# A change to a kernel

A Trainium2 kernel in raw Bass. Each change is traced through the code before it is run; then its result is given, and at the end why.

## The inputs

From the reference program:

~~~python
kernel_name = 'mk_seq_preln_d2_jaxref_r8_a6b657'
~~~

The reference program's inputs, by name, type and shape:

~~~text
L0_attn_x: float32 [32, 256, 128]
L0_attn_qkv_w: float32 [128, 384]
L0_attn_qkv_b: float32 [384]
L0_attn_proj_w: float32 [128, 128]
L0_attn_proj_b: float32 [128]
L0_ffn_Wp1: float32 [128, 128]
L0_ffn_bp1: float32 [128]
L0_ffn_Wp2: float32 [128, 8]
L0_ffn_bp2: float32 [8]
L0_ffn_W1: float32 [8, 128, 256]
L0_ffn_b1: float32 [8, 256]
L0_ffn_W2: float32 [8, 256, 128]
L0_ffn_b2: float32 [8, 128]
L0_ffn_Wo: float32 [128, 128]
L0_ffn_bo: float32 [128]
L1_attn_time_decay: float32 [128]
L1_attn_time_mix_k: float32 [128]
L1_attn_time_mix_v: float32 [128]
L1_attn_time_mix_r: float32 [128]
L1_attn_Wk: float32 [128, 128]
L1_attn_Wv: float32 [128, 128]
L1_attn_Wr: float32 [128, 128]
L1_attn_Wo: float32 [128, 128]
L1_ffn_router_ln_scale: float32 [128]
L1_ffn_router_ln_bias: float32 [128]
L1_ffn_router_w: float32 [8, 128]
L1_ffn_router_b: float32 [8]
L1_ffn_expert_ln_scale: float32 [8, 128]
L1_ffn_expert_ln_bias: float32 [8, 128]
L1_ffn_w1: float32 [8, 512, 128]
L1_ffn_b1: float32 [8, 512]
L1_ffn_w2: float32 [8, 128, 512]
L1_ffn_b2: float32 [8, 128]
~~~

## The kernel

This version passes the check below. Parts that the changes do not touch are left out, as marked.

~~~python
from contextlib import ExitStack
import concourse.bass as bass
from concourse import mybir
from concourse.alu_op_type import AluOpType as ALU
ACT = mybir.ActivationFunctionType
AX = mybir.AxisListType
F32 = mybir.dt.float32
BF16 = mybir.dt.bfloat16
I32 = mybir.dt.int32
U32 = mybir.dt.uint32
P = 128
N_BATCH, SEQ, C = 32, 256, 128
TOKENS = N_BATCH * SEQ
TPG = 4
GT = TPG * P
# ... lines 16 to 18 left out
TILES = TOKENS // P
HEADS = 16
HD = C // HEADS
# ... lines 22 to 40 left out
ROW = C + 1
# ... lines 42 to 49 left out
class Chip:
# ... lines 51 to 53 left out
    def sb(self, ctx, name, shape, dt):
        return ctx.enter_context(self.nc.sbuf_tensor(self.phase + name, shape, dt))
    def ps(self, ctx, name, shape, dt=F32):
        return ctx.enter_context(self.nc.psum_tensor(self.phase + name, shape, dt))
    def sem(self, ctx, name):
        return ctx.enter_context(self.nc.semaphore(name))
    def dram(self, name, shape, dt):
        return self.nc.dram_tensor(name, shape, dt, kind="Internal").ap()
def rows(v):
    return bass.AP(tensor=v.tensor, offset=v.offset, ap=[[0, P]] + [list(x) for x in v.ap])
def column(v):
    return v.rearrange("(p a) -> p a", a=1)
def wait(eng, sem, count):
    if isinstance(count, int):
# ... lines 68 to 72 left out
def wait_apart(eng, always, sem, count):
    if isinstance(count, int):
        eng.wait_ge(sem, count)
        return
    held = eng.to_reg(count)
    eng.wait_ge(always, 1)
    eng.wait_ge(sem, held)
    eng.free_register(held)
# ... lines 81 to 96 left out
def attention(nc, chip, X, ident, x_in, qkv_w, qkv_b, proj_w, proj_b):
    qscale = float(HD) ** -0.5
    with ExitStack() as ctx:
        def sb(name, shape, dt=F32):
            return chip.sb(ctx, name, shape, dt)
        Wqkv, Wproj = sb("Wqkv", [P, 3 * C]), sb("Wproj", [P, C])
        Wqk = sb("Wqk", [P, 2, C])
        qb, qbs, kb = sb("qb", [P, 1]), sb("qbs", [P, 1]), sb("kb", [P, 1])
        vb, pb = sb("vb", [P, C]), sb("pb", [P, C])
        QP, KP = sb("QP", [P, BUFS, 2, PAIRS, GT], BF16), sb("KP", [P, BUFS, PAIRS, GT], BF16)
        V = sb("V", [P, BUFS, TPG, HEADS, VW])
        Xs, XN = sb("Xs", [P, TPG, C]), sb("XN", [P, TPG, C])
        stat, mv = sb("stat", [P, TPG, 6]), sb("mv", [P, TPG, 2])
# ... lines 110 to 122 left out
        CD = chip.dram("shift_rows", [GROUPS, C_ROWS, HEADS, GT], BF16)
# ... lines 124 to 127 left out
        def sem(name):
            return chip.sem(ctx, "a_" + name)
# ... lines 130 to 154 left out
        def last(r, ahead):
            return r + ahead >= GROUPS
        block = ctx.enter_context(nc.Block())
        @block.sync
        def _(sp):
            xv = x_in.rearrange("b (t p) c -> p (b t) c", p=P)
            def load_x(n):
                a, b = X_CHUNKS[n]
                sp.dma_start(X[:, a * TPG:b * TPG, :], xv[:, a * TPG:b * TPG, :]).then_inc(x_chunk[n], 16)
            load_x(0)
            for dst, src in ((Wqkv[:, :], qkv_w), (Wproj[:, :], proj_w), (vb[:, :], rows(qkv_b[2 * C:3 * C])),
                             (pb[:, :], rows(proj_b))):
                sp.dma_start(dst, src).then_inc(weights_in, 16)
            for n, dst in enumerate((qb, kb)):
                for half in range(2):
                    src = qkv_b[n * C:(n + 1) * C].rearrange("(j i d a) -> i d j a", i=2, d=HD, a=1)[half]
                    sp.dma_start(dst[half * HALF:(half + 1) * HALF, :], src, allow_slow_non_contiguous=True).then_inc(weights_in, 16)
            load_x(1)
            load_x(2)
            def store(g):
                sp.wait_ge(parts_ready, (g + 1) * 2)
                for part, d in ((QS, QD), (KS, KD)):
                    sp.dma_start(d[bass.ds(g, 1)].rearrange("g s i d j t -> (i d j) (g s) t"), part[:, :, :])\
                        .then_inc(parts_stored, 16)
            def pack(g, buf):
                sp.wait_ge(parts_stored, (g + 1) * 32)
                for half in range(2):
                    at = HALF * half
                    for n, run_ in enumerate(RUNS):
                        q_parts = QD[bass.ds(g, 1), 0:run_, half].rearrange("g s d j t -> (g s) d (j t)")
                        k_part = KD[bass.ds(g, 1), n, half].rearrange("g d j t -> g d (j t)")\
# ... lines 186 to 191 left out
            def shift_out(g):
                sp.wait_ge(ct_out, g + 1)
                sp.dma_start(CD[bass.ds(g, 1)].rearrange("g r h t -> (g r h) t"), CT[:, :]).then_inc(ct_stored, 16)
            def shift_in(g, buf):
                sp.wait_ge(ct_stored, (g + 1) * 16)
                for half in range(2):
                    src = CD[bass.ds(g, 1)].rearrange("g r (j i) t -> i (g r) j t", i=2)[half]
                    at = HALF * half + K_ROWS
                    sp.dma_start(QP[at:at + C_ROWS, buf, half], src).then_inc(shifted, 16)
# ... lines 201 to 226 left out
        def _(pool):
            nc.gpsimd.memset(V[:, :, :, :, HD:VW], 1.0).then_inc(ones_set, 1)
            def norm(g, chunk=None):
                if chunk is not None:
                    wait_apart(pool, ones_set, x_chunk[chunk], 16)
                if not (isinstance(g, int) and g == 0):
                    wait_apart(pool, ones_set, xn_done, g * TPG)
                nc.gpsimd.tensor_copy(Xs[:, :, :], X[:, bass.ds(g * TPG, TPG), :]).then_inc(xs_copied, 1)
                wait_apart(pool, ones_set, xs_copied, g + 1)
                nc.gpsimd.tensor_tensor(X[:, bass.ds(g * TPG, TPG), :], Xs[:, :, :],
                                        pb[:, :].unsqueeze(1).to_broadcast([P, TPG, C]), ALU.add).then_inc(x_biased, 1)
# ... lines 238 to 245 left out
            def split(g):
                for n, (full, f, rem, part) in enumerate(((q_out, qf, qr, QS), (k_out, kf, kr, KS))):
                    base = g * 4 + 2 * n
                    wait_apart(pool, ones_set, full, (g + 1) * 2)
                    nc.gpsimd.tensor_tensor(rem[:, :], f[:, :], part[:, 0, :], ALU.subtract).then_inc(splits, 1)
                    wait_apart(pool, ones_set, splits, base + 1)
                    nc.gpsimd.tensor_copy(part[:, 1, :], rem[:, :]).then_inc(splits, 1)
                    wait_apart(pool, ones_set, splits, base + 2)
                    nc.gpsimd.tensor_tensor(part[:, 2, :], rem[:, :], part[:, 1, :], ALU.subtract)\
                        .then_inc(parts_ready, 1)
# ... lines 256 to 270 left out
            split(0)
            norm(1, 1)
            split(1)
            norm(2, 1)
            split_max(0, 0)
            split(2)
            def step(g, r):
# ... lines 278 to 281 left out
                if not last(r, 3):
                    split(g + 3)
            run(step, pool)
        @block.scalar
        def _(act):
# ... lines 287 to 289 left out
            for n in range(2):
                nc.scalar.copy(Wqk[:, n, :].rearrange("p (i d j) -> p i d j", i=2, d=HD),
                               Wqkv[:, n * C:(n + 1) * C].rearrange("p (j i d) -> p i d j", i=2, d=HD))\
                    .then_inc(wqk_set, 1)
            def xnt(g):
                act.wait_ge(xnt_full, g + 1)
                act.wait_ge(v_full, g)
                nc.scalar.copy(XNT[:, :], MB[:, :]).then_inc(xnt_out, 1)
            def q_k(g, full, f, part, out, bias, scale):
                act.wait_ge(full, g + 1)
# ... lines 300 to 308 left out
            def ct(g):
                act.wait_ge(ct_full, g + 1)
                act.wait_ge(ct_stored, g * 16)
                nc.scalar.copy(CT[:, :], MB[0:C_ROWS * HEADS, :]).then_inc(ct_out, 1)
            def ot(g):
                act.wait_ge(ot_full, g + 1)
                act.wait_ge(proj_full, g)
                nc.scalar.copy(OT[:, :], MB[:, :]).then_inc(ot_out, 1)
            def exps(g, u, r):
                act.wait_ge(score_full, g * UNITS + (u + 1))
                if u % QUAD == 0 and not (isinstance(g, int) and g * UNITS + u < PRB):
                    act.wait_ge(pv_full, g * QUADS + ((u - PRB) // QUAD + 1))
                nc.scalar.activation(PR[:, u % PRB, :], SC[(r * UNITS + u) % SCB][:, :], ACT.Exp).then_inc(exp_out, 1)
            def sums(g, f):
                act.wait_ge(pv_full, g * QUADS + 2 * (f + 1))
                if not (isinstance(g, int) and g * FILLS + f < 2):
                    act.wait_ge(pvt_full, g * FILLS + (f - 1))
                nc.scalar.copy(PVS[:, f % 2, :], PV[f % 2][:, :]).then_inc(pv_out, 1)
# ... lines 327 to 354 left out
        def _(dve):
            nc.vector.memset(QP[:, 0].rearrange("p i j t -> p (i j t)").bitcast(F32), 0.0).then_inc(zeros_set, 1)
            def norm_stats(g, t):
                if t == 0:
                    dve.wait_ge(xs_copied, g + 1)
                    dve.wait_ge(xn_done, g * TPG)
                nc.vector.bn_stats(stat[:, t, :], Xs[:, t, :]).then_inc(stats, 1)
                wait_apart(dve, ones_set, stats, g * TPG + (t + 1))
                nc.vector.bn_aggr(mv[:, t, :], stat[:, t, :]).then_inc(aggr, 1)
            def normed(g):
                dve.wait_ge(newton, (g + 1) * (NEWTON_OPS + 2))
                if not (isinstance(g, int) and g == 0):
# ... lines 367 to 370 left out
            def values(g, buf):
                if not (isinstance(g, int) and g < BUFS):
# ... lines 373 to 378 left out
            def row_max(g, w, buf):
                t, j = divmod(w, PAIRS)
                dve.wait_ge(max_full, g * MAXU + (w + 1))
                if w == 0 and not (isinstance(g, int) and g < BUFS):
                    dve.wait_ge(shift, (g - BUFS + 1) * 4)
                nc.vector.tensor_reduce(MX[:, buf, t, 2 * j:2 * j + 2], PM[w % 2][:, :].rearrange("p (h m) -> p h m", h=2),
                                        AX.X, ALU.max).then_inc(max_out, 1)
            def heads(g, f):
# ... lines 387 to 390 left out
                if f == 0 and not (isinstance(g, int) and g == 0):
# ... lines 392 to 398 left out
            def residual(g):
                dve.wait_ge(proj_full, g + 1)
                xg = X[:, bass.ds(g * TPG, TPG), :]
# ... lines 402 to 405 left out
            for t in range(TPG):
                norm_stats(0, t)
# ... lines 408 to 411 left out
            for t in range(TPG):
                norm_stats(1, t)
            normed(1)
            for w in range(MAXU):
# ... lines 416 to 418 left out
                if w == 24:
                    for t in range(TPG):
                        norm_stats(2, t)
# ... lines 422 to 424 left out
            def step(g, r):
                for u in range(UNITS):
# ... lines 427 to 433 left out
                    if u in (0, 1, 2, 4) and not last(r, 3):
                        norm_stats(g + 3, (0, 1, 2, 4).index(u))
# ... lines 436 to 447 left out
        def _(pe):
# ... lines 449 to 461 left out
            def v(g, free, count):
                wait(pe, free, count)
                for t in range(TPG):
                    mm = nc.tensor.matmul(MB[:, tile_cols(t)], XNT[:, tile_cols(t)], Wqkv[:, 2 * C:3 * C],
                                          start=True, stop=True)
                mm.then_inc(v_full, 1)
            def max_scores(g, w, buf):
# ... lines 469 to 472 left out
                if not (isinstance(g, int) and g * MAXU + w < 2):
# ... lines 474 to 478 left out
            def scores(g, u, r):
# ... lines 480 to 483 left out
                if not (isinstance(g, int) and g * UNITS + u < SCB):
# ... lines 485 to 490 left out
            def pv(g, n, buf):
# ... lines 492 to 495 left out
                if n % 2 == 0 and not (isinstance(g, int) and g * FILLS + n // 2 < 2):
# ... lines 497 to 600 left out
def prepare(nc, chip, X, ident, chosen, W1T, W2T, B1, t):
# ... lines 602 to 605 left out
    with ExitStack() as ctx:
        def sb(name, shape, dt=F32):
            return chip.sb(ctx, name, shape, dt)
        Wp1, Wp2, b1c, b2r = sb("Wp1", [C, C]), sb("Wp2", [C, EB]), sb("bp1c", [C, 1]), sb("bp2r", [P, EB])
        L, LN = sb("L", [N_BATCH, C]), sb("LN", [N_BATCH, C])
        LT, NT = sb("LT", [C, N_BATCH]), sb("NT", [C, N_BATCH])
        stat, mv, var = sb("nstat", [N_BATCH, 6]), sb("nmv", [N_BATCH, 2]), sb("nvar", [N_BATCH, 1])
        ny, ntmp = sb("nny", [N_BATCH, NEWTON + 1, 1]), sb("nntmp", [N_BATCH, 2 * NEWTON, 1])
        logits, best, index = sb("logits", [N_BATCH, EB]), sb("best", [N_BATCH, 8]), sb("index", [N_BATCH, 8], U32)
        last_rows = chip.dram("last_rows", [N_BATCH, C], F32)
        PT, PN = (chip.ps(ctx, n, [P, GT]) for n in ("npt", "npn"))
        (w_in, rows_out, rows_in, chain, newton, t_full, t_out, n_full, n_out, l_full, found, stored) = (
            chip.sem(ctx, "n_" + n) for n in ("w_in rows_out rows_in chain newton t_full t_out n_full n_out l_full "
                                              "found stored").split())
# ... lines 620 to 624 left out
        (e_in, c_full, c_out, a_full, a_out, a_scaled, b_full, b_out, bias_full, bias_out) = (
            chip.sem(ctx, "f_" + n) for n in "e_in c_full c_out a_full a_out a_scaled b_full b_out bias_full bias_out".split())
# ... lines 627 to 629 left out
        def _(sp):
            for dst, src in ((Wp1[:, :], Wp1d), (Wp2[:, :], Wp2d), (b1c[:, :], column(bp1)), (b2r[:, :], rows(bp2))):
                sp.dma_start(dst, src).then_inc(w_in, 16)
            sp.dma_start(last_rows.rearrange("(a b) c -> a b c", a=1), X[P - 1:P, TPB - 1::TPB, :]).then_inc(rows_out, 16)
            sp.wait_ge(rows_out, 16)
            sp.dma_start(L[:, :], last_rows).then_inc(rows_in, 16)
            for dst, src in ((lrow[:, 0, :], t["L1_ffn_expert_ln_scale"]), (lrow[:, 1, :], t["L1_ffn_expert_ln_bias"]),
                             (brow[:, :], t["L1_ffn_b1"])):
                sp.dma_start(dst, src).then_inc(e_in, 16)
# ... lines 639 to 645 left out
        def _(dve):
            dve.wait_ge(w_in, 64)
            dve.wait_ge(rows_in, 16)
            nc.vector.bn_stats(stat[:, :], L[:, :]).then_inc(chain, 1)
            dve.wait_ge(chain, 1)
            nc.vector.bn_aggr(mv[:, :], stat[:, :]).then_inc(chain, 1)
            dve.wait_ge(chain, 2)
            nc.vector.tensor_scalar(var[:, :], mv[:, 1:2], LN_EPS, None, ALU.add).then_inc(chain, 1)
            dve.wait_ge(chain, 3)
# ... lines 655 to 657 left out
            newton_rsqrt(nc.vector, w_in, newton, 1, ny, var[:, :], ntmp)
            nc.vector.tensor_scalar(LN[:, :], L[:, :], mv[:, 0:1], ny[:, NEWTON, 0:1], ALU.subtract, ALU.mult)\
                .then_inc(chain, 1)
# ... lines 661 to 663 left out
            nc.vector.tensor_tensor(logits[:, :], PT[0:N_BATCH, 0:EB], b2r[0:N_BATCH, :], ALU.add).then_inc(chain, 1)
            dve.wait_ge(chain, 5)
            nc.vector.max(best[:, :], logits[:, :]).then_inc(chain, 1)
            dve.wait_ge(chain, 6)
# ... lines 668 to 684 left out
        def _(act):
            act.wait_ge(w_in, 64)
            act.wait_ge(n_full, 1)
            nc.scalar.activation(NT[:, :], PN[:, 0:N_BATCH], ACT.Gelu, bias=b1c[:, 0:1]).then_inc(n_out, 1)
            for e in range(E):
                act.wait_ge(b_full, e + 1)
                nc.scalar.copy(W2T[:, e, :], PB[e % 2][:, :]).then_inc(b_out, 1)
        @block.tensor
        def _(pe):
            pe.wait_ge(w_in, 64)
            pe.wait_ge(chain, 4)
# ... lines 696 to 727 left out
def mixers(nc, chip, X, ident, chosen, sorted_rows, next_rows, second_less_first, t):
# ... lines 729 to 732 left out
    LAST = 6
    with ExitStack() as ctx:
        def sb(name, shape, dt=F32):
            return chip.sb(ctx, name, shape, dt)
        W1e, W2e = sb("W1e", [P, 2, BPG, F]), sb("W2e", [P, 2, BPG, FT, C])
        biases, Be = sb("biases", [P, E, NB]), sb("Be", [P, 2, BPG, NB])
        brow = sb("brow", [E, NB, P])
        sel = sb("sel", [1, N_BATCH], U32)
        Wo, bo, one_row = sb("Wo", [P, C]), sb("bo", [1, C]), sb("one_row", [1, P])
        Wraw, WT = sb("Wraw", [P, 3, C]), sb("WT", [P, 3, C])
        tmv, tmr, dec, decb = sb("tmv", [P, 1]), sb("tmr", [P, 1]), sb("dec", [P, 1]), sb("decb", [P, SEQ])
        zero = sb("zero", [P, SEQ])
        rw, rwT, rwS = sb("rw", [ER, C]), sb("rwT", [P, ER]), sb("rwS", [P, ER])
# ... lines 746 to 751 stand in the diff
        EQ, EQ2, M = sb("EQ", [P, TPG, ER]), sb("EQ2", [P, TOP, TPG, ER]), sb("M", [P, TOP, TPG, ER])
        M12 = sb("M12", [P, TPG, ER], BF16)
        top, which = sb("top", [P, TOP, TPG]), sb("which", [P, TOP, TPG])
        revi, rev = sb("revi", [P, ER], I32), sb("rev", [P, ER])
        starti = sb("starti", [P, ER], I32)
        tri, ones = sb("tri", [P, P]), sb("ones", [P, P])
        trib, onesb = sb("trib", [P, P], BF16), sb("onesb", [P, P], BF16)
        keep = sb("keep", [P, ER, TPG + 1])
        D1, SX = sb("D1", [P, ER, TPG + 1]), sb("SX", [P, ER, TPG + 1])
        SL, slot = sb("SL", [P, TPG, ER]), sb("slot", [P, TOP, TPG])
        SI = sb("SI", [P, 2, TOP, TPG], U32)
        HT, RT, YT, VT, ZT = (sb(n, [P, GT]) for n in ("HT", "RT", "YT", "VT", "ZT"))
        G = sb("G", [P, BPG, FT, SEQ])
        ST = sb("ST", [P, BPG, SEQ + 1])
        WM = sb("WM", [P, 2, 2, C])
        rest = sb("rest", [P, 2])
        TH, MM = sb("TH", [P, TPG, C]), sb("MM", [P, TPG, C])
        stat = [sb(f"bst{n}", [P, TPG, 6]) for n in range(3)]
        mv = [sb(f"bmv{n}", [P, TPG, 2]) for n in range(3)]
        var, ny, ntmp = sb("bva", [P, 3 * TPG]), sb("bny", [P, NEWTON + 1, 3 * TPG]), sb("bnt", [P, 2 * NEWTON, 3 * TPG])
        PT, PR_, PO, PVV, PG, PQ = (chip.ps(ctx, n, [P, GT]) for n in ("bpt", "bpr", "bpo", "bpv", "bpg", "bpq"))
        PH = [chip.ps(ctx, f"bph{n}", [P, GT]) for n in range(BPG)]
        def sem(name):
            return chip.sem(ctx, "b_" + name)
        (w_in, sel_in, zero_set, act_set, dve_set, pe_set, w_exp) = (
            sem(n) for n in ("w_in", "sel_in", "zero_set", "act_set", "dve_set", "pe_set", "w_exp"))
        stats = [sem(f"stats{n}") for n in range(3)]
        aggr = [sem(f"aggr{n}") for n in range(3)]
        var_set = [sem(f"var{n}") for n in range(3)]
        newton, tables, consts, mix_set = (sem(n) for n in ("newton", "tables", "consts", "mix_set"))
# ... lines 782 to 791 stand in the diff
        def tiles(m, g):
            return m[:, bass.ds(g * TPG, TPG), :]
        def tiles1(m, g):
            return m[:, bass.ds(g * TPG, TPG)]
        def run(step, eng):
            first, turns = LAST + 2, (GROUPS - 1 - (LAST + 2)) // 2
            for k in range(first):
                step(k, k)
            with eng.Fori(0, turns) as i:
                for r in range(2):
                    step(i * 2 + (first + r), first + r)
            for k in range(first + 2 * turns, GROUPS + LAST):
                step(k, k)
        def at(r, d):
            return 0 <= r - d < GROUPS
        block = ctx.enter_context(nc.Block())
        @block.sync
        def _(sp):
# ... lines 810 to 818 left out
            for dst, src in loads:
                sp.dma_start(dst, src).then_inc(w_in, 16)
# ... lines 821 to 823 left out
            def experts(g, r):
                for b in range(BPG):
                    e = sp.value_load(sel[0:1, bass.ds(g * BPG + b, 1)], min_val=0, max_val=E - 1)
                    sp.dma_start(W1e[:, r % 2, b, :], t["L0_ffn_W1"][bass.ds(e, 1)].rearrange("e k f -> k (e f)"))\
                        .then_inc(w_exp, 16)
                    sp.dma_start(W2e[:, r % 2, b, :, :], t["L0_ffn_W2"][bass.ds(e, 1)].rearrange(
                        "e (n p) h -> p (e n) h", n=FT)).then_inc(w_exp, 16)
                    sp.dma_start(Be[:, r % 2, b, :], biases[:, bass.ds(e, 1), :].rearrange("p e n -> p (e n)"))\
# ... lines 832 to 840 left out
            sp.wait_ge(scattered, 16 * SHARE * GROUPS)
        @block.gpsimd
        def _(pool):
            pool.wait_ge(w_in, 16 * (N_IN - 1))
# ... lines 845 to 855 left out
            def rsqrts(k, r):
                norms = [n for n in range(3) if at(r, 2 * n)]
                for n in norms:
                    g = k - 2 * n
                    wait_apart(pool, w_in, aggr[n], (g + 1) * TPG)
                    if not (isinstance(g, int) and g == 0):
                        wait_apart(pool, w_in, applied[n], g * TPG)
                    slope, least = (1.0, LN_EPS) if n < 2 else (1.0 + LN2_EPS, LN_EPS * LN2_EPS)
                    nc.gpsimd.tensor_scalar(var[:, n * TPG:(n + 1) * TPG], mv[n][:, :, 1], slope, least,
                                            ALU.mult, ALU.add).then_inc(var_set[n], 1)
                for n in norms:
                    wait_apart(pool, w_in, var_set[n], k - 2 * n + 1)
                part = slice(norms[0] * TPG, (norms[-1] + 1) * TPG)
                nc.gpsimd.tensor_scalar(ny[:, 0, part].bitcast(I32), var[:, part].bitcast(I32), -0.5, RSQRT_SEED,
                                        ALU.mult, ALU.add).then_inc(newton, 1)
                wait_apart(pool, w_in, newton, k * (NEWTON_OPS + 1) + 1)
                newton_rsqrt(nc.gpsimd, w_in, newton, k * (NEWTON_OPS + 1) + 1, ny[:, :, part], var[:, part],
# ... lines 873 to 878 stand in the diff
                    wait_apart(pool, w_in, placed, (g + 1) * 6)
                    wait_apart(pool, w_in, goals_in, g + 1)
                    wait_apart(pool, w_in, z_copied, (g + 1) * TOP)
                    if not (isinstance(g, int) and g == 0):
                        wait_apart(pool, w_in, scattered, g * (16 * SHARE))
                for i in tiles_:
                    for n in range(TOP):
                        nc.gpsimd.indirect_dma_start(out=sorted_rows, out_offset=bass.IndirectOffsetOnAxis(
                            ap=SI[:, r % 2, n, i:i + 1], axis=0), in_=ZX[:, r % 2, n, i, :], in_offset=None)\
                            .then_inc(scattered, 16)
            pool.wait_ge(dve_set, 14)
            def step(k, r):
                if at(r, 6):
                    scatter(k - 6, r - 6, range(TPG // 2))
# ... lines 893 to 896 left out
                if at(r, 0):
                    add_norm(k)
            run(step, pool)
        @block.scalar
        def _(act):
            act.wait_ge(w_in, 16 * (N_IN - 1))
            nc.scalar.activation(dec[:, :], dec[:, :], ACT.Exp).then_inc(act_set, 1)
            act.wait_ge(act_set, 1)
            nc.scalar.activation(dec[:, :], dec[:, :], ACT.Exp, scale=-1.0).then_inc(act_set, 1)
            act.wait_ge(act_set, 2)
            act.wait_ge(zero_set, 1)
            nc.scalar.activation(decb[:, :], zero[:, :], ACT.Identity, bias=dec[:, 0:1]).then_inc(act_set, 1)
            def turned(g, full, out, dst, used, per):
                act.wait_ge(full, g + 1)
# ... lines 911 to 916 stand in the diff
                if b == 0 and not (isinstance(g, int) and g == 0):
                    act.wait_ge(r_full, g)
                for n in range(FT):
                    nc.scalar.activation(G[:, b, n, :], PH[b][:, n * SEQ:(n + 1) * SEQ], ACT.Gelu,
                                         bias=Be[:, r % 2, b, n:n + 1]).then_inc(g_out, 1)
            def reasoned(g, r):
                act.wait_ge(r_full, g + 1)
                if not (isinstance(g, int) and g == 0):
                    act.wait_ge(o_full, g)
                for b in range(BPG):
                    nc.scalar.activation(RT[:, b * SEQ:(b + 1) * SEQ], PR_[:, b * SEQ:(b + 1) * SEQ], ACT.Identity,
                                         bias=Be[:, r % 2, b, FT:NB]).then_inc(r_out, 1)
            def values(g):
                act.wait_ge(v_full, g + 1)
                if not (isinstance(g, int) and g == 0):
                    act.wait_ge(o2_full, g)
                nc.scalar.copy(VT[:, :], PVV[:, :]).then_inc(v_out, 1)
            def gate(g):
                act.wait_ge(gate_full, g + 1)
                if not (isinstance(g, int) and g == 0):
                    act.wait_ge(gated, g)
                nc.scalar.activation(TH[:, :, :], PG[:, :].rearrange("p (t c) -> p t c", t=TPG), ACT.Tanh, scale=0.5)\
                    .then_inc(gate_out, 1)
            def copies(g, r):
                act.wait_ge(applied[2], (g + 1) * TPG)
                if not (isinstance(g, int) and g < 2):
                    act.wait_ge(scattered, (g - 1) * (16 * SHARE))
                for n in range(TOP):
                    nc.scalar.copy(ZX[:, r % 2, n, :, 0:C], ZN[:, :, :]).then_inc(z_copied, 1)
            def step(k, r):
# ... lines 947 to 952 stand in the diff
                    turned(k - 3, yt_full, yt_out, YT, gate_full, 1)
                if at(r, 1):
                    gelus(k - 1, 0, r - 1)
                    gelus(k - 1, 1, r - 1)
                if at(r, 5):
                    turned(k - 5, zt_full, zt_out, ZT, lg_full, 1)
# ... lines 959 to 964 stand in the diff
            dve.wait_ge(w_in, 16 * (N_IN - 1))
            dve.wait_ge(pe_set, 1)
            nc.vector.tensor_copy(biases[:, :, :].rearrange("p e n -> p n e"),
                                  PT[:, 0:NB * E].rearrange("p (n e) -> p n e", n=NB)).then_inc(dve_set, 1)
            dve.wait_ge(pe_set, 2)
            nc.vector.tensor_copy(WT[:, :, :], PO[:, 0:3 * C].rearrange("p (n c) -> p n c", n=3)).then_inc(dve_set, 1)
            for n, m in enumerate((tmv, tmr)):
                nc.vector.tensor_scalar(rest[:, n:n + 1], m[:, :], -1.0, 1.0, ALU.mult, ALU.add).then_inc(mix_set, 1)
            dve.wait_ge(mix_set, 2)
            dve.wait_ge(dve_set, 2)
            for n, m in enumerate((tmv, tmr)):
                nc.vector.tensor_scalar(WM[:, n, 0, :], WT[:, n, :], m[:, 0:1], None, ALU.mult).then_inc(mix_set, 1)
                nc.vector.tensor_scalar(WM[:, n, 1, :], WT[:, n, :], rest[:, n:n + 1], None, ALU.mult).then_inc(mix_set, 1)
            nc.vector.memset(one_row[:, :], 1.0).then_inc(dve_set, 1)
            nc.vector.memset(ST[:, :, 0:1], 0.0).then_inc(dve_set, 1)
            dve.wait_ge(pe_set, 3)
            nc.vector.tensor_copy(rwT[:, :], PG[:, 0:ER]).then_inc(dve_set, 1)
            nc.vector.tensor_scalar(rwS[:, :], PG[:, 0:ER], rls[:, 0:1], None, ALU.mult).then_inc(dve_set, 1)
            nc.vector.tensor_scalar(rlbb[:, :], ident[:, :], 0.0, rlb[:, 0:1], ALU.mult, ALU.add).then_inc(dve_set, 1)
            dve.wait_ge(pe_set, 4)
            nc.vector.tensor_tensor(rbias[:, :], PQ[:, 0:ER], rbr[:, :], ALU.add).then_inc(dve_set, 1)
            dve.wait_ge(consts, 7)
            nc.vector.tensor_copy(rev[:, :], revi[:, :]).then_inc(dve_set, 1)
            nc.vector.tensor_copy(SX[:, :, TPG], starti[:, :]).then_inc(dve_set, 1)
            nc.vector.tensor_copy(trib[:, :], tri[:, :]).then_inc(dve_set, 1)
            nc.vector.tensor_copy(onesb[:, :], ones[:, :]).then_inc(dve_set, 1)
            nc.vector.memset(keep[:, :, 0:1], 0.0).then_inc(dve_set, 1)
# ... lines 992 to 1007 stand in the diff
                    if n == 2:
                        dve.wait_ge(z_copied, g * TOP)
# ... lines 1010 to 1016 stand in the diff
                dve.wait_ge(yt_out, g + 1)
                if not (isinstance(g, int) and g == 0):
                    dve.wait_ge(gate_full, g)
                for b in range(BPG):
                    nc.vector.tensor_tensor_scan(ST[:, b, 1:SEQ + 1], decb[:, :], YT[:, b * SEQ:(b + 1) * SEQ], 0.0,
                                                 ALU.mult, ALU.add).then_inc(scanned, 1)
# ... lines 1023 to 1029 stand in the diff
                dve.wait_ge(gate_out, g + 1)
                dve.wait_ge(o2_full, g + 1)
                nc.vector.scalar_tensor_tensor(out=MM[:, :, :], in0=TH[:, :, :], scalar=1.0,
# ... lines 1033 to 1039 stand in the diff
                return x.unsqueeze(2).to_broadcast([P, TPG, ER])
            def over_t(x):
                return x.unsqueeze(1).to_broadcast([P, TPG, ER])
            def best_two(g, r):
                done = [0]
                def link(ins):
                    done[0] += 1
                    ins.then_inc(chain, 1)
                    dve.wait_ge(chain, g * 12 + done[0])
                dve.wait_ge(lg_full, g + 1)
                nc.vector.tensor_tensor(L1[:, :, :], PT[:, 0:TPG * ER].rearrange("p (t e) -> p t e", t=TPG),
                                        over_t(rbias[:, :]), ALU.add).then_inc(lg_out, 1)
                dve.wait_ge(lg_out, g + 1)
                for n, l in enumerate((L1, L2)):
                    link(nc.vector.tensor_reduce(top[:, n, :], l[:, :, :], AX.X, ALU.max))
                    link(nc.vector.tensor_tensor(EQ[:, :, :], l[:, :, :], over_e(top[:, n, :]), ALU.is_equal))
                    link(nc.vector.tensor_tensor(EQ[:, :, :], EQ[:, :, :], over_t(rev[:, :]), ALU.mult))
                    link(nc.vector.tensor_reduce(which[:, n, :], EQ[:, :, :], AX.X, ALU.max))
# ... lines 1058 to 1061 left out
                if not (isinstance(g, int) and g == 0):
                    dve.wait_ge(ranks_full, g)
                nc.vector.tensor_tensor(M12[:, :, :], M[:, 0, :, :], M[:, 1, :, :], ALU.add).then_inc(masked, 1)
                link(nc.vector.tensor_tensor(tiles1(second_less_first, g), top[:, 1, :], top[:, 0, :], ALU.subtract))
                if not (isinstance(g, int) and g < 2):
                    dve.wait_ge(scattered, (g - 1) * (16 * SHARE))
                nc.vector.tensor_copy(ZX[:, r % 2, :, :, C].bitcast(I32), goal[:, :, bass.ds(g * TPG, TPG)])\
                    .then_inc(goals_in, 1)
            def places(g, r):
                done = [0]
                def link(ins):
                    done[0] += 1
                    ins.then_inc(placed, 1)
                    dve.wait_ge(placed, g * 6 + done[0])
                nc.vector.tensor_copy(D1[:, :, 0], SX[:, :, TPG]).then_inc(run_in, 1)
                dve.wait_ge(ranks_full, g + 1)
                link(nc.vector.tensor_copy(D1[:, :, 1:], PVV[:, TPG * ER:2 * TPG * ER].rearrange(
                    "p (t e) -> p e t", t=TPG)))
                dve.wait_ge(run_in, g + 1)
                link(nc.vector.tensor_tensor_scan(SX[:, :, :].rearrange("p e t -> p (e t)"),
                                                  keep[:, :, :].rearrange("p e t -> p (e t)"),
                                                  D1[:, :, :].rearrange("p e t -> p (e t)"), 0.0, ALU.mult, ALU.add))
                link(nc.vector.tensor_tensor(SL[:, :, :], PVV[:, 0:TPG * ER].rearrange("p (t e) -> p t e", t=TPG),
                                             SX[:, :, 0:TPG].rearrange("p e t -> p t e"), ALU.add))
                link(nc.vector.tensor_tensor(EQ2[:, :, :, :], M[:, :, :, :],
                                             SL[:, :, :].unsqueeze(1).to_broadcast([P, TOP, TPG, ER]), ALU.mult))
                link(nc.vector.tensor_reduce(slot[:, :, :], EQ2[:, :, :, :], AX.X, ALU.add))
                if not (isinstance(g, int) and g < 2):
                    dve.wait_ge(scattered, (g - 1) * (16 * SHARE))
# ... lines 1091 to 1103 stand in the diff
                    best_two(k - 5, r - 5)
# ... lines 1105 to 1115 stand in the diff
        def _(pe):
            wait(pe, w_in, 16 * (N_IN - 1))
            for n in range(NB):
                mm = nc.tensor.transpose(PT[:, n * E:(n + 1) * E], brow[:, n, :], ident[0:E, 0:E])
            mm.then_inc(pe_set, 1)
            for n in range(3):
                mm = nc.tensor.transpose(PO[:, tile_cols(n)], Wraw[:, n, :], ident[:, :])
            mm.then_inc(pe_set, 1)
            nc.tensor.transpose(PG[:, 0:ER], rw[:, :], ident[0:ER, 0:ER]).then_inc(pe_set, 1)
            wait(pe, dve_set, 7)
            nc.tensor.matmul(PQ[:, 0:ER], rlbb[:, :], rwT[:, :], start=True, stop=True).then_inc(pe_set, 1)
            wait(pe, dve_set, 14)
            wait(pe, mix_set, 6)
            def turn(src, ready, full, g, free, count):
                wait(pe, ready, (g + 1) * TPG)
                wait(pe, free, count)
                for n in range(TPG):
                    mm = nc.tensor.transpose(PT[:, tile_cols(n)], src[:, n, :], ident[:, :])
                mm.then_inc(full, 1)
            def first_product(g, r):
                wait(pe, ht_out, g + 1)
                wait(pe, w_exp, (g + 1) * (3 * 16 * BPG))
                if not (isinstance(g, int) and g == 0):
# ... lines 1139 to 1144 left out
            def second_product(g, r):
                wait(pe, g_out, (g + 1) * BPG * FT)
                if not (isinstance(g, int) and g == 0):
# ... lines 1148 to 1153 left out
            def by_rows(bank, src, w, full):
                for n in range(TPG):
                    mm = nc.tensor.matmul(bank[:, tile_cols(n)], src[:, tile_cols(n)], w, start=True, stop=True)
                mm.then_inc(full, 1)
            def ffn_out(g):
                wait(pe, r_out, (g + 1) * BPG)
                if not (isinstance(g, int) and g == 0):
                    wait(pe, x_ffn, g)
                for n in range(TPG):
                    nc.tensor.matmul(PO[:, tile_cols(n)], RT[:, tile_cols(n)], Wo[:, :], start=True, stop=False)
                    mm = nc.tensor.matmul(PO[:, tile_cols(n)], one_row[:, :], bo[:, :], start=False, stop=True)
                mm.then_inc(o_full, 1)
            def ranks(g, free):
                wait(pe, masked, g + 1)
# ... lines 1168 to 1170 left out
                nc.tensor.matmul(PVV[:, TPG * ER:2 * TPG * ER], onesb[:, :], m12, start=True, stop=True)\
                    .then_inc(ranks_full, 1)
            def values_gates(g, r):
                wait(pe, scanned, (g + 1) * BPG)
                wait(pe, yt_out, g + 1)
                if not (isinstance(g, int) and g == 0):
                    wait(pe, v_out, g)
                if at(r, 2):
                    wait(pe, placed, (g - 1) * 6)
# ... lines 1180 to 1182 left out
                if not (isinstance(g, int) and g == 0):
# ... lines 1184 to 1190 left out
            def rwkv_out(g):
                wait(pe, v_out, g + 1)
                if not (isinstance(g, int) and g == 0):
# ... lines 1194 to 1200 left out
            def step(k, r):
# ... lines 1202 to 1213 left out
                if at(r, 1):
                    turn(HN, applied[0], ht_full, k - 1, *before)
                    before = (ht_out, k)
                if at(r, 3):
                    turn(YN, applied[1], yt_full, k - 3, *before)
# ... lines 1219 to 1221 left out
                if at(r, 5):
                    turn(ZN, applied[2], zt_full, k - 5, *before)
# ... lines 1224 to 1229 left out
def plan(nc, chip, next_rows, second_less_first, gates, tile_expert, tile_row, sorted_rows, NT):
    E = next_rows.shape[1]
    with ExitStack() as ctx:
        def sb(name, shape, dt=F32):
            return chip.sb(ctx, name, shape, dt)
# ... lines 1235 to 1239 left out
        after, moved = sb("after", [1, NT, E - 1]), sb("moved", [1, NT, E - 1])
        cnt, shift, at = sb("cnt", [1, NT]), sb("shift", [1, NT]), sb("at", [1, NT])
        headi = sb("headi", [1, E], U32)
        empty = sb("empty", [P, SUB, ROW])
        consts, chain, exped, pads_in, pad_set = (chip.sem(ctx, "p_" + n) for n in "consts chain exped pads_in pad_set".split())
        block = ctx.enter_context(nc.Block())
        @block.gpsimd
        def _(pool):
# ... lines 1248 to 1252 left out
            nc.gpsimd.memset(empty[:, :, C:ROW].bitcast(I32), 4 * TOKENS).then_inc(pad_set, 1)
# ... lines 1254 to 1257 left out
        def _(sp):
            sp.wait_ge(pad_set, 2)
            sp.wait_ge(chain, 1)
            for e in range(E):
                row = sp.value_load(headi[0:1, e:e + 1], min_val=0, max_val=E * CAP - E_SLOTS)
                sp.dma_start(sorted_rows[bass.ds(row, E_SLOTS), :].rearrange("(n p) c -> p n c", p=P), empty[:, :, :])\
# ... lines 1264 to 1266 left out
        def _(dve):
            done = [0]
            def link(ins):
                done[0] += 1
                ins.then_inc(chain, 1)
                dve.wait_ge(chain, done[0])
# ... lines 1273 to 1286 left out
            link(nc.vector.tensor_reduce(cnt[:, :], after[:, :, :], AX.X, ALU.add))
# ... lines 1288 to 1291 left out
            link(nc.vector.tensor_reduce(shift[:, :], moved[:, :, :], AX.X, ALU.add))
# ... lines 1293 to 1299 left out
def routed_experts(nc, chip, X, ident, sorted_rows, gates, tile_expert, tile_row, W1T, W2T, B1, b2, out, NT):
# ... lines 1301 to 1305 left out
    with ExitStack() as ctx:
        def sb(name, shape, dt=F32):
            return chip.sb(ctx, name, shape, dt)
        W1e, b1e, b2e = sb("W1x", [P, TURN, H]), sb("b1x", [P, TURN, HT]), sb("b2x", [P, E, C])
# ... lines 1310 to 1312 left out
        YS = sb("YS", [P, 2, SUB, C])
        Y = sb("Y", [P, 2, 2, LOAD, C])
        results = chip.dram("results", [2 * TOKENS, C], F32)
        PT = chip.ps(ctx, "xpt", [P, E_SLOTS])
# ... lines 1317 to 1319 left out
        (w1_in, gathered, t_full, t_out, h_full, h_out, y_full, y_out, scattered, tgt, y_in, mixed, added,
         x_out) = (chip.sem(ctx, "x_" + n) for n in (
             "w1_in gathered t_full t_out h_full h_out y_full y_out scattered tgt y_in mixed added x_out").split())
# ... lines 1323 to 1332 left out
        def at(r, d):
            return 0 <= r - d < NT
        def early(g, n):
            return isinstance(g, int) and g < n
        def store(sp, n):
            sp.wait_ge(added, (n + 1) * LOAD)
            sp.dma_start(out.rearrange("b (t p) c -> p (b t) c", p=P)[:, n * LOAD:(n + 1) * LOAD, :],
                         X[:, n * LOAD:(n + 1) * LOAD, :]).then_inc(x_out, 16)
        block = ctx.enter_context(nc.Block())
        @block.sync
        def _(sp):
            sp.dma_start(b2e[:, :, :], rows(b2)).then_inc(idx_ok, 16)
            sp.wait_ge(idx_ok, 16)
            def load_rows(j, r):
                row = sp.value_load(tile_row[0:1, bass.ds(j, 1)], min_val=0, max_val=E * CAP - E_SLOTS)
# ... lines 1348 to 1352 left out
                sp.dma_start(GX[:, r % TURN, :, :], sorted_rows[bass.ds(row, E_SLOTS), :].rearrange("(n p) c -> p n c", p=P))\
                    .then_inc(gathered, 16)
            def load(j, r):
                e = sp.value_load(tile_expert[0:1, bass.ds(j, 1)], min_val=0, max_val=E - 1)
# ... lines 1357 to 1361 left out
                sp.dma_start(W1e[:, r % TURN, :], W1T[:, bass.ds(e, 1), :].rearrange("p e h -> p (e h)")).then_inc(w1_in, 16)
                sp.dma_start(b1e[:, r % TURN, :], B1[:, bass.ds(e, 1), :].rearrange("p e h -> p (e h)")).then_inc(w1_in, 16)
# ... lines 1364 to 1368 left out
            sp.wait_ge(scattered, NT * SUB * 16)
# ... lines 1370 to 1381 left out
        def _(pool):
            def scatter(j, r):
                wait_apart(pool, idx_ok, tgt, j + 1)
                wait_apart(pool, idx_ok, y_out, j + 1)
                if not early(j, 1):
                    wait_apart(pool, idx_ok, scattered, j * SUB * 16)
                for n in range(SUB):
                    nc.gpsimd.indirect_dma_start(out=results, out_offset=bass.IndirectOffsetOnAxis(
                        ap=IT[:, r % TURN, n:n + 1], axis=0), in_=YS[:, r % 2, n, :], in_offset=None,
                        bounds_check=2 * TOKENS - 1, oob_is_err=False).then_inc(scattered, 16)
# ... lines 1392 to 1396 left out
        def _(dve):
            def targets(j, r):
                dve.wait_ge(gathered, (j + 1) * 16)
                if not early(j, TURN):
                    dve.wait_ge(scattered, (j - (TURN - 1)) * SUB * 16)
                nc.vector.tensor_copy(IT[:, r % TURN, :], GX[:, r % TURN, :, C].bitcast(U32)).then_inc(tgt, 1)
            def results_out(j, r):
                dve.wait_ge(y_full, j + 1)
                if not early(j, 2):
                    dve.wait_ge(scattered, (j - 1) * SUB * 16)
                e = dve.value_load(tile_expert[0:1, bass.ds(j, 1)], min_val=0, max_val=E - 1)
                bias = b2e[:, bass.ds(e, 1), :].to_broadcast([P, SUB, C])
# ... lines 1409 to 1416 left out
            for n in range(TILES // LOAD):
                dve.wait_ge(y_in, 32 * (n + 1))
                for i in range(LOAD):
                    tile = n * LOAD + i
                    for k in range(2):
                        if k:
                            dve.wait_ge(mixed, tile + 1)
                        nc.vector.scalar_tensor_tensor(out=X[:, tile, :], in0=Y[:, n % 2, k, i, :],
                                                       scalar=gates[:, k, tile:tile + 1], in1=X[:, tile, :],
                                                       op0=ALU.mult, op1=ALU.add).then_inc((mixed, added)[k], 1)
        @block.scalar
        def _(act):
            def turned(j, r):
# ... lines 1430 to 1432 left out
                nc.scalar.copy(GT_[:, r % 2, :], PT[:, :]).then_inc(t_out, 1)
# ... lines 1434 to 1448 left out
        def _(pe):
            def turn(j, r):
# ... lines 1451 to 1453 left out
                for n in range(SUB):
                    mm = nc.tensor.transpose(PT[:, n * P:(n + 1) * P], GX[:, r % TURN, n, 0:C], ident[:, :])
# ... lines 1456 to 1464 left out
            def second_product(j, r):
                e = pe.value_load(tile_expert[0:1, bass.ds(j, 1)], min_val=0, max_val=E - 1)
# ... lines 1467 to 1469 left out
                for i in range(SUB):
                    for n in range(HT):
                        mm = nc.tensor.matmul(PY[r % 2][:, i * P:(i + 1) * P], HG[:, r % 2, n, i * P:(i + 1) * P],
                                              W2T[:, bass.ds(e, 1), n * P:(n + 1) * P].rearrange("p e c -> p (e c)"), start=(n == 0), stop=(n == HT - 1))
# ... lines 1474 to 1482 left out
def network(nc, t, out):
# ... lines 1484 to 1488 left out
    with ExitStack() as ctx:
        X = chip.sb(ctx, "X", [P, TILES, C], F32)
# ... lines 1491 to 1503 left out
        attention(nc, chip, X, ident, t["L0_attn_x"], t["L0_attn_qkv_w"], t["L0_attn_qkv_b"],
# ... lines 1505 to 1508 left out
        prepare(nc, chip, X, ident, chosen, W1T, W2T, B1, t)
        chip.phase = "mix_"
        mixers(nc, chip, X, ident, chosen, sorted_rows, next_rows, second_less_first, t)
# ... lines 1512 to 1517 left out
        routed_experts(nc, chip, X, ident, sorted_rows, gates, tile_expert, tile_row, W1T, W2T, B1, t["L1_ffn_b2"], out, NT)
# ... lines 1519 to 1534 left out
~~~

## The check

Each version is built for the chip and then run in the instruction-level simulator with its race detector on. The run must end, and the outputs must be finite and agree with the reference within bounds. A version can fail by a data race, a semaphore race, a deadlock, NaN or inf, wrong values, a read of memory that it has not written, or a refusal by the build. The simulator fills memory that was never written with NaN and refuses most reads of bytes that still belong to an earlier tile.

## Change 1, to the kernel above

~~~diff
--- before.py
+++ after.py
@@ -746,6 +746,8 @@
         rls, rlb, rbr, rbias = sb("rls", [P, 1]), sb("rlb", [P, 1]), sb("rbr", [P, ER]), sb("rbias", [P, ER])
         rlbb = sb("rlbb", [P, P])
         HN, YN, ZN = (sb(n, [P, TPG, C]) for n in ("HN", "YN", "ZN"))
+        XA = sb("XA", [P, 2, TPG, C])
+        XF, XR = sb("XF", [P, TPG, C]), sb("XR", [P, TPG, C])
         ZX = sb("ZX", [P, 2, TOP, TPG, ROW])
         goal = sb("goal", [P, TOP, TILES], I32)
         L1, L2 = sb("L1", [P, TPG, ER]), sb("L2", [P, TPG, ER])
@@ -782,10 +784,10 @@
         applied = [sem(f"applied{n}") for n in range(3)]
         (hn_added, ht_full, ht_out, h1_full, g_out, r_full, r_out, o_full, x_ffn, yt_full, yt_out, scanned,
          v_full, v_out, gate_full, gate_out, o2_full, gated, x_rwkv, zt_full, zt_out, lg_full, lg_out,
-         z_copied, goals_in, chain, masked, ranks_full, placed, run_in, scattered) = (sem(n) for n in (
+         z_copied, goals_in, chain, masked, ranks_full, placed, run_in, scattered, xa_in, xf_back, xr_back) = (sem(n) for n in (
              "hn_added ht_full ht_out h1_full g_out r_full r_out o_full x_ffn yt_full yt_out scanned "
              "v_full v_out gate_full gate_out o2_full gated x_rwkv zt_full zt_out lg_full lg_out z_copied goals_in "
-             "chain masked ranks_full placed run_in scattered").split())
+             "chain masked ranks_full placed run_in scattered xa_in xf_back xr_back").split())
         N_IN = 15
         def tile_cols(n):
             return slice(n * P, (n + 1) * P)
@@ -873,6 +875,7 @@
                              ntmp[:, :, part])
             def add_norm(g):
                 wait_apart(pool, w_in, applied[0], (g + 1) * TPG)
+                wait_apart(pool, w_in, xa_in, g + 1)
                 nc.gpsimd.tensor_tensor(tiles(X, g), tiles(X, g), HN[:, :, :], ALU.add).then_inc(hn_added, 1)
             def scatter(g, r, tiles_):
                 if tiles_[0] == 0:
@@ -911,6 +914,13 @@
                 if not (isinstance(g, int) and g == 0):
                     act.wait_ge(used, g * per)
                 nc.scalar.copy(dst[:, :], PT[:, :]).then_inc(out, 1)
+            def ahead(g, r):
+                if not (isinstance(g, int) and g < 2):
+                    act.wait_ge(applied[0], (g - 1) * TPG)
+                nc.scalar.copy(XA[:, r % 2], tiles(X, g)).then_inc(xa_in, 1)
+            def back(g, full, src, out):
+                act.wait_ge(full, g + 1)
+                nc.scalar.copy(tiles(X, g), src[:, :, :]).then_inc(out, 1)
             def gelus(g, b, r):
                 act.wait_ge(h1_full, g * BPG + (b + 1))
                 act.wait_ge(w_exp, (g + 1) * (3 * 16 * BPG))
@@ -947,6 +957,12 @@
                 if at(r, 4):
                     values(k - 4)
                     gate(k - 4)
+                if at(r + 1, 0):
+                    ahead(k + 1, r + 1)
+                if at(r, 2):
+                    back(k - 2, x_ffn, XF, xf_back)
+                if at(r, 4):
+                    back(k - 4, x_rwkv, XR, xr_back)
                 if at(r, 1):
                     turned(k - 1, ht_full, ht_out, HT, h1_full, BPG)
                 if at(r, 3):
@@ -959,6 +975,7 @@
                     copies(k - 5, r - 5)
                 if at(r, 1):
                     reasoned(k - 1, r - 1)
+            ahead(0, 0)
             run(step, act)
         @block.vector
         def _(dve):
@@ -992,16 +1009,16 @@
             nc.vector.memset(ZX[:, :, :, :, :].rearrange("p b k t c -> p (b k t c)"), 0.0).then_inc(dve_set, 1)
             dve.wait_ge(dve_set, 14)
             dve.wait_ge(act_set, 3)
-            def norm_stats(n, g):
+            def norm_stats(n, g, src):
                 if not (isinstance(g, int) and g == 0):
                     wait_apart(dve, w_in, applied[n], g * TPG)
                 for i in range(TPG):
-                    nc.vector.bn_stats(stat[n][:, i, :], X[:, bass.ds(g * TPG + i, 1), :].rearrange("p a c -> p (a c)"))\
+                    nc.vector.bn_stats(stat[n][:, i, :], src[:, i, :])\
                         .then_inc(stats[n], 1)
                 wait_apart(dve, w_in, stats[n], (g + 1) * TPG)
                 for i in range(TPG):
                     nc.vector.bn_aggr(mv[n][:, i, :], stat[n][:, i, :]).then_inc(aggr[n], 1)
-            def apply(n, g, dst, used, per):
+            def apply(n, g, src, dst, used, per):
                 dve.wait_ge(newton, (g + (2 * n + 1)) * (NEWTON_OPS + 1))
                 if not (isinstance(g, int) and g == 0):
                     dve.wait_ge(used, g * per)
@@ -1010,7 +1027,7 @@
                     if n == 0:
                         dve.wait_ge(hn_added, g)
                 for i in range(TPG):
-                    nc.vector.tensor_scalar(dst[:, i, :], X[:, bass.ds(g * TPG + i, 1), :].rearrange("p a c -> p (a c)"),
+                    nc.vector.tensor_scalar(dst[:, i, :], src[:, i, :],
                                             mv[n][:, i, 0:1], ny[:, NEWTON, n * TPG + i:n * TPG + i + 1], ALU.subtract, ALU.mult)\
                         .then_inc(applied[n], 1)
             def scan(g):
@@ -1023,7 +1040,10 @@
             def ffn_residual(g):
                 dve.wait_ge(o_full, g + 1)
                 dve.wait_ge(hn_added, g + 1)
-                nc.vector.scalar_tensor_tensor(out=tiles(X, g), in0=PO[:, :].rearrange("p (t c) -> p t c", t=TPG), scalar=0.3,
+                if not (isinstance(g, int) and g == 0):
+                    dve.wait_ge(xf_back, g)
+                    dve.wait_ge(applied[1], g * TPG)
+                nc.vector.scalar_tensor_tensor(out=XF[:, :, :], in0=PO[:, :].rearrange("p (t c) -> p t c", t=TPG), scalar=0.3,
                                                in1=tiles(X, g), op0=ALU.mult, op1=ALU.add).then_inc(x_ffn, 1)
                 dve.wait_ge(x_ffn, g + 1)
             def rwkv_residual(g):
@@ -1033,7 +1053,11 @@
                                                in1=PQ[:, :].rearrange("p (t c) -> p t c", t=TPG), op0=ALU.add,
                                                op1=ALU.mult).then_inc(gated, 1)
                 dve.wait_ge(gated, g + 1)
-                nc.vector.scalar_tensor_tensor(out=tiles(X, g), in0=MM[:, :, :], scalar=0.5, in1=tiles(X, g),
+                dve.wait_ge(xf_back, g + 1)
+                if not (isinstance(g, int) and g == 0):
+                    dve.wait_ge(xr_back, g)
+                    dve.wait_ge(applied[2], g * TPG)
+                nc.vector.scalar_tensor_tensor(out=XR[:, :, :], in0=MM[:, :, :], scalar=0.5, in1=tiles(X, g),
                                                op0=ALU.mult, op1=ALU.add).then_inc(x_rwkv, 1)
                 dve.wait_ge(x_rwkv, g + 1)
             def over_e(x):
@@ -1091,13 +1115,14 @@
                 link(nc.vector.tensor_copy(SI[:, r % 2, :, :], slot[:, :, :]))
             def step(k, r):
                 if at(r, 0):
-                    norm_stats(0, k)
+                    dve.wait_ge(xa_in, k + 1)
+                    norm_stats(0, k, XA[:, r % 2])
                 if at(r, 2):
                     ffn_residual(k - 2)
-                    norm_stats(1, k - 2)
+                    norm_stats(1, k - 2, XF)
                 if at(r, 4):
                     rwkv_residual(k - 4)
-                    norm_stats(2, k - 4)
+                    norm_stats(2, k - 4, XR)
                 if at(r, 3):
                     scan(k - 3)
                 if at(r, 5):
@@ -1105,11 +1130,11 @@
                 if at(r, 5):
                     places(k - 5, r - 5)
                 if at(r, 0):
-                    apply(0, k, HN, ht_full, 1)
+                    apply(0, k, XA[:, r % 2], HN, ht_full, 1)
                 if at(r, 2):
-                    apply(1, k - 2, YN, yt_full, 1)
+                    apply(1, k - 2, XF, YN, yt_full, 1)
                 if at(r, 4):
-                    apply(2, k - 4, ZN, zt_full, 1)
+                    apply(2, k - 4, XR, ZN, zt_full, 1)
             run(step, dve)
             nc.vector.tensor_copy(next_rows[:, :], SX[:, :, TPG]).then_inc(tables, 1)
         @block.tensor
~~~

### Trace

**Step 1. Hunks in order.**
- Hunk 1: new SBUF tiles `XA` [P,2,TPG,C], `XF` and `XR` [P,TPG,C], fp32.
- Hunk 2: three new semaphores, `xa_in`, `xf_back`, `xr_back`; the names tuple and string both gain them in the same order.
- Hunk 3: Pool `add_norm` gains a wait on `xa_in`.
- Hunk 4: ScalarE functions `ahead` (X to XA) and `back` (XF or XR to X).
- Hunk 5: both placed in the ACT `step`.
- Hunk 6: `ahead(0, 0)` before `run(step, act)`.
- Hunks 7 and 8: `norm_stats` and `apply` take `src` in place of X.
- Hunk 9: `ffn_residual` writes XF, with waits on `xf_back` and `applied[1]`.
- Hunk 10: `rwkv_residual` writes XR, with waits on `xf_back`, `xr_back` and `applied[2]`.
- Hunk 11: call sites in the DVE `step`.

**Step 2. Loop ranges.** TOKENS is 8192 and GT is 512, so there are 16 groups. With LAST = 6, `run` does k = 0..7 statically, then 3 turns of r = 8, 9 (k = 8..13), then k = 14..21. `ahead(k + 1, r + 1)` is gated by `at(r + 1, 0)`. It covers group 1 at k = 0, groups 9..14 in the loop and group 15 at k = 14; at k = 15, r + 1 = 16 stops it. `ahead(0, 0)` supplies group 0. The total is 16 increments of `xa_in`, and DVE's last wait is `xa_in` >= 16 at k = 15. Counts match.

**Step 3. XA parity.** In the loop, r + 1 is 9 or 10 and k + 1 is 9 + 2i or 10 + 2i, so the slots are 1 and 0, equal to the group's parity. DVE reads `XA[:, r % 2]` for group k, also by parity. Are the slots reused too early? `ahead(g)` overwrites group g-2 and waits `applied[0]` >= (g-1)*4. For g = 2 that is 4, all four applies of group 0; for g = 9 it is 32, groups 0..7. Those applies follow the bn_stats reads through the stats, aggr and newton waits. The WAR is closed by `act.wait_ge(applied[0], (g - 1) * TPG)`. The guard `g < 2` skips only slots never used.

**Step 4. X[g] accesses.** ACT reads X[g] in `ahead`, then Pool rewrites it in `add_norm`, which now waits `xa_in` >= g+1. DVE's `ffn_residual(g)` reads it after `hn_added` >= g+1. ACT's `back` writes it after `x_ffn` >= g+1, and that increment sits on the very instruction that read X. `rwkv_residual(g)` reads after `xf_back` >= g+1, and the second `back` writes after `x_rwkv` >= g+1. Each neighbouring pair has a completion semaphore. At one step ACT touches k+1, k-2 and k-4 while Pool writes X[k]: disjoint slices.

**Step 5. XF and XR.** Is XF overwritten while ACT or DVE still reads it? For g = 1 the waits are `xf_back` >= 1 (ACT's copy of group 0) and `applied[1]` >= 4 (its four applies). For g = 15 they are 15 and 60. `norm_stats(1, k - 2, XF)` and `apply(1, ...)` follow `dve.wait_ge(x_ffn, g + 1)`, so the same-engine read after write, which the Trainium skill's VectorE page says needs a semaphore, is covered. XR has the same shape with `xr_back`, `applied[2]` and `x_rwkv`. No byte is read before its writer.

**Step 6. Deadlock, ACT against DVE and Pool.** ACT order in step k: `values`/`gate`(k-4), `ahead(k+1)`, `back(k-2)`, `back(k-4)`, `turned(k-1)`, `turned(k-3)`, `gelus`, `turned(k-5)`, `copies`, `reasoned(k-1)`.
- `ahead(k+1)` needs DVE step k-1's `apply(0)`, which needs Pool `rsqrts(k-1)` and work of ACT step k-1, already issued.
- `back(k-2)` needs DVE `ffn_residual(k-2)` in step k. In front of it DVE needs `xa_in` >= k+1, produced in ACT step k-1. The residual needs `xf_back` >= k-2 (ACT step k-1), `hn_added` >= k-1 (Pool step k-2), and `o_full` >= k-1, fed by `reasoned(k-2)`, last in ACT step k-1.
- `back(k-4)` needs `rwkv_residual(k-4)`: `gate_out` and `v_out` come earlier in the same ACT step, `xf_back` >= k-3 from ACT step k-2, `xr_back` >= k-4 from step k-1, `applied[2]` >= (k-4)*4 from DVE step k-1.

First trips: k = 0 has only `ahead(1)`, no wait. At k = 1, `ahead(2)` waits `applied[0]` >= 4, made by DVE step 0 with no `ht_full` wait. At k = 2, `back(0)` waits `x_ffn` >= 1, whose own first-group waits are skipped. Last: at k = 17 `back(15, x_ffn)` and at k = 19 `back(15, x_rwkv)`; both match DVE calls.

**Step 7. Deadlock through PE.** Could `ffn_out(k-2)` or `rwkv_out(k-4)` stand behind `turn(YN, ...)`, which waits `ht_out` >= k? That count comes from `turned(k-1)`, now behind both `back` calls, and would close a cycle. The calls themselves are in left-out lines. Twelve left-out lines of PE's `step` precede `turn(HN, ...)`, enough for these calls. The printed lines show no cycle, though this one stays unproved. `values_gates(k-4)` waits `placed` >= (k-5)*6 (DVE step k-1) and `scanned` >= (k-3)*BPG (`scan(k-4)`, DVE step k-1); neither needs ACT past `gate`.

**Step 8. Pool cycle.** `add_norm(k)` waits `xa_in` >= k+1, from ACT step k-1, which waits only for DVE step k-2's `apply(0)`. No loop.

**Step 9. Legality and space.** `nc.scalar.copy` moves fp32 SBUF to SBUF on 128 partitions with equal [P,4,128] shapes; values stay fp32. `scalar_tensor_tensor` reads one PSUM input (`PO`) plus SBUF in the first residual and two SBUF inputs in the second, all starting at partition 0. `bn_stats` gets [P,128], as its earlier rearranged slice gave. Tiles add 4096 + 2048 + 2048 = 8192 bytes per partition. X is 32 KiB and the mixers' larger printed tiles come to roughly 60 KiB; the sizes of `W1T`, `W2T` and `B1` are left out, so the total cannot be formed. Three semaphores more is small growth.

**Step 10. PSUM.** `x_ffn` still fires when DVE has read `PO`, and PE's `wait(pe, x_ffn, g)` still guards the bank. `gated` still covers PQ. The new ACT copies touch no PSUM.

**Step 11. Weighing.** Every new buffer has a write-to-read and a read-to-rewrite semaphore with the right count at first, middle and last trips. The riskiest new access is ACT's write of X[g] in `back`, closed by `act.wait_ge(full, g + 1)` and, towards the next reader, by `dve.wait_ge(xf_back, g + 1)`. The residual risk is a PE order in the left-out lines that would hang, and after it space. The forecast is a pass.

Verdict before the run: it passes the check (chance of passing: 85 in 100).

### Result

The version passed the check.

## Why change 1 passed

A near version failed with a data race:

~~~text
RaceCondition: Single-core race (core 0)
WRITE(mix_XF) without proper synchronization with prior op READ(mix_XF) which is DVE instruction #1794, but this WRITE is only synchronized with DVE instructions through #1789.
[cut]
~~~

From that version to this one:

~~~diff
--- before.py
+++ after.py
@@ -1043,4 +1043,5 @@
                 if not (isinstance(g, int) and g == 0):
                     dve.wait_ge(xf_back, g)
+                    dve.wait_ge(applied[1], g * TPG)
                 nc.vector.scalar_tensor_tensor(out=XF[:, :, :], in0=PO[:, :].rearrange("p (t c) -> p t c", t=TPG), scalar=0.3,
                                                in1=tiles(X, g), op0=ALU.mult, op1=ALU.add).then_inc(x_ffn, 1)
@@ -1056,4 +1057,5 @@
                 if not (isinstance(g, int) and g == 0):
                     dve.wait_ge(xr_back, g)
+                    dve.wait_ge(applied[2], g * TPG)
                 nc.vector.scalar_tensor_tensor(out=XR[:, :, :], in0=MM[:, :, :], scalar=0.5, in1=tiles(X, g),
                                                op0=ALU.mult, op1=ALU.add).then_inc(x_rwkv, 1)
~~~

The likeliest break is the reuse of the single buffer `XF`. `ffn_residual(g)` rewrites it while two engines have read group g-1 from it: ScalarE in `back`, and VectorE itself in `bn_stats` and in the `tensor_scalar` of `apply(1, ...)`. `xf_back` covers only the ScalarE copy, and `wait_apart(dve, w_in, stats[n], (g + 1) * TPG)` covers the statistics reads. The four apply reads are covered by `dve.wait_ge(applied[1], g * TPG)`: 4 at g = 1, 60 at g = 15.

The near version lacks that line. Its message reports a write of `mix_XF` against an earlier read by DVE #1794, with waits reaching DVE only through #1789. The instruction is not named; it is likely one of those `tensor_scalar` reads, since the other VectorE reads of `XF` already have a wait. `norm_stats(1, ...)` also waits on `applied[1]`, but only after the residual has written.

The rule comes from the message: the checker does not take issue order on VectorE as completion of an earlier read. `XR` is reused in the same way, with `dve.wait_ge(applied[2], g * TPG)` before its write; no run shows that half alone. The skill's VectorE page warns only of a same-engine read after write; what this write after read would do on a chip is not run.

The trace in hindsight. The forecast was right. Step 5 decided it, pairing `xf_back` with `applied[1]`, although step 11 ranked `back`'s write of X as riskier.

Step 1 ends at "Hunk 11: call sites"; the diff has 12 hunks, the `apply` calls being in the twelfth. Step 8's "which waits only for DVE step k-2's `apply(0)`" is false of ACT step k-1: `ahead(k)` stands behind `values(k-5)` and `gate(k-5)`, which wait on `v_full`, `o2_full`, `gate_full` and `gated`. None of these needs `add_norm(k)`, so there is still no cycle.

Step 7 guessed at the PE order in left-out lines, and step 9 left the space total open. The pass settles both for the build and simulator.

To carry over. When a change routes data through a single-buffered staging tile, list every reader of the previous group, the writing engine's own later reads included, and find a completion wait for each before the next write. A wait placed after the write does not cover them, and one on another engine's reader does not cover the writing engine's own reads unless that engine had itself waited for them.
